# A change to a kernel

A Trainium2 kernel in raw Bass. Each change is traced through the code before it is run; then its result is given, and at the end why.

## The inputs

The reference program's inputs, by name, type and shape:

~~~text
x: float32 [16, 256, 1024]
ctx_2048: float32 [16, 256, 1024]
L0_attn_w_q: float32 [1024, 1024]
L0_attn_w_k: float32 [1024, 1024]
L0_attn_w_v: float32 [1024, 1024]
L0_attn_w_o: float32 [1024, 1024]
L0_ffn_A: float32 [8, 64, 1024]
L0_ffn_B: float32 [8, 1024, 64]
L0_ffn_Wr: float32 [8, 1024]
L0_ffn_br: float32 [8]
~~~

## The kernel

This version passes the check below. Parts that the changes do not touch are left out, as marked.

~~~python
from contextlib import ExitStack
import numpy as np
import concourse.bass as bass
from concourse import mybir
F32 = mybir.dt.float32
F16 = mybir.dt.float16
BF16 = mybir.dt.bfloat16
ALU = mybir.AluOpType
ACT = mybir.ActivationFunctionType
AX = mybir.AxisListType
P = 128
NB = 16
T = 256
NT = T // P
D = 1024
DT = D // P
H = 16
HD = D // H
NPAIR = H // 2
GROUP = 128
NG = D // GROUP
BANK = 512
# ... lines 23 to 26 left out
ER = E * R
ERT = ER // P
# ... lines 29 to 46 left out
def split_product(pe, out, lhs, rhs, n_tiles, part=None):
    for a in part or range(n_tiles):
        for k, (i, j) in enumerate(((0, 1), (1, 0), (0, 0))):
            last = pe.matmul(out, lhs(i, a), rhs(j, a), start=a == 0 and k == 0,
                             stop=a == n_tiles - 1 and k == 2)
    return last
# ... lines 53 to 64 left out
def masked_scores(dve, scores, least, bank, mask, done):
    for n, cols in enumerate((slice(0, P), slice(P, 3 * P))):
        dve.tensor_tensor_reduce(scores[:, cols], bank[:, cols], mask[:, cols], 1.0, NO_SCORE,
# ... lines 68 to 80 left out
def program(nc, x, ctx, w_q, w_k, w_v, w_o, A, B, Wr, br, rope_cos, rope_sin, out):
    scratch = nc.dram_tensor("after_self_attention", (NB, T, D), F32, kind="Internal").ap()
    with ExitStack() as st:
        def sb(name, shape, dt=F32):
            return st.enter_context(nc.sbuf_tensor(name, shape, dt))
        ident = sb("ident", [P, P])
        mask = sb("mask", [P, 3 * P])
        ps_j = [st.enter_context(nc.psum_tensor(f"ps_j{k}", [P, BANK], F32)) for k in range(NJ)]
        ps_s = [st.enter_context(nc.psum_tensor(f"ps_s{k}", [P, BANK], F32)) for k in range(2)]
        ps_t = [st.enter_context(nc.psum_tensor(f"ps_t{k}", [P, BANK], F32)) for k in range(2)]
        ps_o = st.enter_context(nc.psum_tensor("ps_o", [P, BANK], F32))
        banks = (ps_j, ps_s, ps_t, ps_o)
        consts = (ident, mask)
        with ExitStack() as st1:
            wT = [st1.enter_context(nc.sbuf_tensor(f"wT{m}", [P, 2, DT, D], F16))
                  for m in range(4)]
            early = [st1.enter_context(nc.sbuf_tensor(name, shape, F32)) for name, shape in
                     (("xin", [P, NT, D]), ("xres", [P, NT, D]), ("cos", [P, 2, T]),
# ... lines 99 to 104 left out
def weights(nc, consts, banks, wT, mats, early, early_from):
# ... lines 106 to 108 left out
    NS = 4
    with ExitStack() as st:
        def sb(name, shape, dt=F32):
            return st.enter_context(nc.sbuf_tensor(name, shape, dt))
        def sem(name):
            return st.enter_context(nc.semaphore(name))
        stage = sb("stage", [P, NS, D])
        above = sb("above", [P, NS, D], F16)
        below = sb("below", [P, NS, D], F16)
# ... lines 118 to 122 left out
        high = sb("high", [P, NS, NG], F16)
        low = sb("low", [P, NS, NG], F16)
# ... lines 125 to 140 left out
        def _(sp):
            for m in range(4):
                rows = mats[m].rearrange("(k p r) i -> k p r i", p=NS, r=P)
                with sp.Fori(0, DT // NS) as k:
                    for p in range(NS):
                        n = NS * k + (DT * m + p)
                        sp.wait_ge(compared, 2 * n + 2)
                        sp.dma_start(stage[:, p, :], rows[k, p]).then_inc(w_in[p], 16)
            for to, source in zip(early, early_from):
                sp.dma_start(to[:], source).then_inc(early_in, 16)
            sp.wait_ge(early_in, 16 * len(early))
        @block.gpsimd
        def _(pool):
# ... lines 154 to 156 left out
            for m in range(4):
                with pool.Fori(0, DT // NS) as k:
                    for u in range(NS):
                        n = NS * k + (DT * m + u)
                        pool.wait_ge(low_done, n + 1)
                        pool.tensor_tensor(
                            diag[:, u, 1], ident_16[:].unsqueeze(1).broadcast_to([P, NG, P]),
                            low[:, u, :].unsqueeze(2).broadcast_to([P, NG, P]), ALU.mult) \
# ... lines 165 to 169 left out
        def _(dve):
            dve.sem_inc(compared, 2 * NS)
            for m in range(4):
                with dve.Fori(0, DT // NS) as k:
                    for u in range(NS):
                        n = NS * k + (DT * m + u)
                        w = stage[:, u, :].rearrange("p (g i) -> p g i", g=NG)
                        dve.wait_ge(w_in[u], 16 * k + (16 * (DT // NS) * m + 16))
# ... lines 178 to 190 left out
                        dve.tensor_scalar(high[:, u, :], scale[:, u, :], W_SCALE, None,
                                          ALU.mult).then_inc(halved, 1)
                        dve.wait_ge(halved, 4 * n + 4)
                        dve.tensor_tensor(low[:, u, :], scaleW[:, u, :], high[:, u, :],
                                          ALU.subtract).then_inc(low_done, 1)
                        for j, (to, op) in enumerate(((above, ALU.is_gt), (below, ALU.is_lt))):
                            dve.tensor_tensor(
                                to[:, u, :].rearrange("p (g i) -> p g i", g=NG), w,
# ... lines 199 to 201 left out
        def _(act):
# ... lines 203 to 208 left out
            def keep(to, u, k, n):
                act.wait_ge(block_done, n + (NS + 1))
                for half in range(2):
                    for j in range(2):
                        act.activation(to[:, half, 4 * j:4 * j + 4, bass.ts(NS * k + u, P)],
# ... lines 214 to 218 left out
            for m in range(4):
                with act.Fori(0, DT // NS) as k:
                    for u in range(NS + 1):
                        if u < NS:
                            diagonals(u, NS * k + (DT * m + u))
                        if u > 0:
                            keep(wT[m], u - 1, k, NS * k + (DT * m + u - 1))
        @block.tensor
        def _(pe):
            pe.sem_inc(block_done, NS)
            for m in range(4):
                with pe.Fori(0, DT // NS) as k:
                    for u in range(NS):
                        n, p = NS * k + (DT * m + u), u % 2
# ... lines 233 to 242 left out
def self_attention(nc, consts, banks, wT, early, x, scratch):
    st = ExitStack()
    def sb(name, shape, dt=F32):
        return st.enter_context(nc.sbuf_tensor(name, shape, dt))
# ... lines 247 to 251 left out
    xT = sb("xT", [P, 2, DT, T], F16)
    y = sb("y", [P, NT, D])
    yT = sb("yT", [P, 2, DT, T], F16)
# ... lines 255 to 270 left out
    order = [("x", 0, k) for k in range(4)]
    for b in range(NB):
        order += [("qk", b, 0), ("v", b, 0), ("v", b, 1), ("v", b, 2), ("qk", b, 1), ("v", b, 3)]
        order += [("qk", b, s) for s in range(2, NPAIR)]
        order += [("o", b - 1, j) for j in range(3) if b > 0]
        order += [("x", b + 1, k) for k in range(3) if b + 1 < NB]
        order += [("o", b - 1, 3)] if b > 0 else []
        order += [("x", b + 1, 3)] if b + 1 < NB else []
        order += [("y", b, k) for k in range(4)]
    order += [("o", NB - 1, j) for j in range(4)]
    place = {c: n for n, c in enumerate(order)}
    def bank(c):
        return ps_j[place[c] % NJ]
    def ready(c):
        return place[c] + 1
    def halves_done(c):
        return len([o for o in order[:place[c] + 1] if o[0] in "xy"])
    with st:
        def sem(name):
            return st.enter_context(nc.semaphore(name))
# ... lines 291 to 294 left out
        j_ready = sem("j_ready")
# ... lines 296 to 318 left out
        def freed(c):
            if c[0] == "qk":
                return raw_done, NPAIR * c[1] + c[2] + 1
            k = place[c] % NJ
            return j_free[k], len([o for o in order[k:place[c] + 1:NJ] if o[0] != "qk"])
        @block.sync
        def _(sp):
            for b in range(NB):
                if b + 1 < NB:
                    sp.wait_ge(j_ready, ready(("x", b, 3)))
# ... lines 329 to 338 left out
                if b > 0:
                    sp.wait_ge(*freed(("o", b - 1, 3)))
# ... lines 341 to 343 left out
            for j in range(4):
                sp.wait_ge(*freed(("o", NB - 1, j)))
# ... lines 346 to 348 left out
        def _(pe):
            def claim(c):
                if place[c] >= NJ:
                    pe.wait_ge(*freed(order[place[c] - NJ]))
                return bank(c)
            def transposes(src, c):
                to = claim(c)
                for a in range(2):
                    for n in range(NT):
                        last = pe.transpose(to[:, bass.ts(a * NT + n, P)],
                                            src[:, n, bass.ts(2 * c[2] + a, P)], ident[:])
                last.then_inc(j_ready, 1)
            def values(b, j):
                to = claim(("v", b, j))
                split_product(pe, to[:], lambda i, a: xT[:, i, a, bass.ts(j // 2, P)],
                              lambda i, a: wvT[:, i, a, bass.ts(j % 2, BANK)], DT) \
                    .then_inc(j_ready, 1)
            def queries(b, s):
                split_product(pe, claim(("qk", b, s))[:, 0:T],
                              lambda i, a: wqT[:, i, a, bass.ts(s, P)],
                              lambda i, a: xT[:, i, a, :], DT)
            def keys(b, s):
                split_product(pe, bank(("qk", b, s))[:, T:2 * T],
                              lambda i, a: wkT[:, i, a, bass.ts(s, P)],
                              lambda i, a: xT[:, i, a, :], DT).then_inc(j_ready, 1)
            def out_product(to, j, part=None):
                n, half = j // 2, j % 2
                return split_product(pe, to[:], lambda i, a: yT[:, i, a, bass.ts(n, P)],
                                     lambda i, a: woT[:, i, a, bass.ts(half, BANK)], DT, part)
            def out_projection(b, j):
                out_product(claim(("o", b, j)), j).then_inc(j_ready, 1)
# ... lines 380 to 383 left out
            for k in range(4):
                pe.wait_ge(*freed(("x", 0, k)))
            for b in range(NB):
                for s in range(NPAIR + 2):
# ... lines 388 to 392 left out
                    elif b > 0 and s == NPAIR:
                        pe.wait_ge(*freed(("y", b - 1, 3)))
                        out_product(claim(("o", b - 1, 0)), 0, range(DT // 2))
# ... lines 396 to 407 left out
                    elif b > 0 and s == NPAIR:
                        out_product(bank(("o", b - 1, 0)), 0, range(DT // 2, DT)) \
                            .then_inc(j_ready, 1)
# ... lines 411 to 441 left out
                if b + 1 < NB:
                    pe.wait_ge(*freed(("x", b + 1, 3)))
            pe.wait_ge(*freed(("y", NB - 1, 3)))
# ... lines 445 to 447 left out
        def _(act):
            def high(dst, c):
                act.wait_ge(j_ready, ready(c))
                act.activation(dst[:, 0, 2 * c[2]:2 * c[2] + 2, :], bank(c)[:], ACT.Copy) \
                    .then_inc(hi_done, 1)
            def high_values(b, j):
                act.wait_ge(j_ready, ready(("v", b, j)))
                act.activation(v[:, 0, j // 2, bass.ts(j % 2, H // 2), 0:HD],
                               bank(("v", b, j))[:].rearrange("p (h d) -> p h d", d=HD),
                               ACT.Copy, scale=1.0 / W_SCALE).then_inc(v_hi, 1)
            for k in range(4):
                high(xT, ("x", 0, k))
            for b in range(NB):
                for s in range(NPAIR + 2):
# ... lines 462 to 469 left out
                    if s < NPAIR:
                        if NPAIR * b + s >= 2:
                            act.wait_ge(qk_done, NPAIR * b + s - 1)
                        act.wait_ge(j_ready, ready(("qk", b, s)))
                        act.activation(raw[:, s % 2].rearrange("p w n -> p (w n)"),
                                       bank(("qk", b, s))[:], ACT.Copy,
# ... lines 476 to 484 left out
                for k in range(4):
                    if b + 1 < NB:
                        high(xT, ("x", b + 1, k))
                for k in range(4):
                    high(yT, ("y", b, k))
# ... lines 490 to 508 left out
        def _(dve):
            def tile_stats(a):
                for j in range(2):
                    dve.bn_stats(stats[:, a, j, :], xin[:, a, bass.ts(j, BANK)]) \
                        .then_inc(ln_stat, 1)
            def norm_sums(b):
                dve.wait_ge(ln_stat, 7 * b + 4)
                dve.memset(nothing[:], 0.0)
                for a in range(NT):
                    dve.bn_aggr(mv[:, a, :], stats[:, a]).then_inc(ln_stat, 1)
                dve.wait_ge(ln_stat, 7 * b + 6)
                dve.tensor_scalar(rstd[:], mv[:, :, 1], LN_EPS, None, ALU.add).then_inc(ln_stat, 1)
            def norm_apply(b, tiles=range(NT)):
                dve.wait_ge(ln_pow, b + 1)
                for a in tiles:
                    dve.tensor_scalar(xin[:, a, :], xin[:, a, :], mv[:, a, 0:1], rstd[:, a:a + 1],
                                      ALU.subtract, ALU.mult).then_inc(ln_done, 1)
            def low(dst, c):
                a = slice(2 * c[2], 2 * c[2] + 2)
                dve.wait_ge(hi_done, halves_done(c))
                dve.tensor_tensor(dst[:, 1, a, :],
                                  bank(c)[:].rearrange("p (a n) -> p a n", a=2), dst[:, 0, a, :],
                                  ALU.subtract).then_inc(freed(c)[0], 1)
            def low_values(b, j):
# ... lines 533 to 535 left out
                dve.scalar_tensor_tensor(
                    v[:, 1, j // 2, heads, 0:HD],
                    bank(c)[:].rearrange("p (h d) -> p h d", d=HD),
                    1.0 / W_SCALE, v[:, 0, j // 2, heads, 0:HD],
                    ALU.mult, ALU.subtract).then_inc(freed(c)[0], 1)
            def add_projection(b, j):
                c = ("o", b, j)
                n, half = j // 2, j % 2
                z = xres[:, n, bass.ts(half, BANK)]
                dve.wait_ge(j_ready, ready(c))
                dve.scalar_tensor_tensor(z, bank(c)[:], 1.0 / W_SCALE, z,
                                         ALU.mult, ALU.add).then_inc(freed(c)[0], 1)
# ... lines 548 to 554 left out
            norm_sums(0)
            norm_apply(0)
            for k in range(4):
                low(xT, ("x", 0, k))
            for b in range(NB):
                for s in range(NPAIR + 2):
# ... lines 561 to 583 left out
                    if s >= 2:
# ... lines 585 to 587 left out
                        if t == 0 and b > 0:
                            dve.wait_ge(j_ready, ready(("y", b - 1, 3)))
# ... lines 590 to 594 left out
                    if b + 1 < NB:
# ... lines 596 to 598 left out
                        if s == 4:
                            tile_stats(1)
                            norm_sums(b + 1)
                        if s == 5:
                            norm_apply(b + 1, (0,))
                        if s == 6:
                            norm_apply(b + 1, (1,))
# ... lines 606 to 618 left out
                for k in range(4):
                    if k == 3 and b > 0:
                        add_projection(b - 1, 3)
                    if b + 1 < NB:
                        low(xT, ("x", b + 1, k))
                for k in range(4):
                    low(yT, ("y", b, k))
# ... lines 626 to 628 left out
def second_half(nc, consts, banks, A, B, Wr, br, scratch, ctx, out):
    ident, mask = consts
    ps_j, ps_s, ps_t, ps_ob = banks
    ps_o = ps_ob[:, 0:2 * NT * PVW].rearrange("p (e n d) -> p e n d", e=2, n=NT)
    st = ExitStack()
    def sb(name, shape, dt=F32):
        return st.enter_context(nc.sbuf_tensor(name, shape, dt))
    def sem(name):
        return st.enter_context(nc.semaphore(name))
    x_t = scratch.rearrange("b (n p) d -> b p n d", p=P)
    ctx_t = ctx.rearrange("b (n p) d -> b p n d", p=P)
# ... lines 640 to 651 stand in the diff
        norms += [("x", b - 1)] if b > 0 else []
        norms += [("q", b + 2)] if b + 2 < NB else []
    norm = {c: n for n, c in enumerate(norms)}
    NSTEP = NPAIR + 1
    with st:
        aT = sb("aT", [P, 2, DT, ER], F16)
        bT = sb("bT", [P, 2, ERT, D], F16)
        rT = sb("rT", [P, 2, DT, E], F16)
        bias = sb("bias", [P, E])
        rank_of = sb("rank_of", [P, E])
        kv = sb("kv", [P, NT, D])
        v = sb("v2", [P, 2, 2, NT, H, HD + 1], F16)
        kT = sb("kT", [P, 2, 2, DT, T], F16)
        qT = sb("qT", [P, 2, 2, DT, T], F16)
        x1 = sb("x1", [P, 2, NT, D])
# ... lines 667 to 673 stand in the diff
        hT = sb("hT", [P, 2, NT, ERT, P], F16)
        prob = sb("prob2", [P, 4, 3 * P])
        probT = sb("probT2", [P, 2, 2, 3 * P], F16)
        negmax = sb("negmax2", [P, 4, NT])
        rinv = sb("rinv2", [P, 2, NT])
        stats = sb("stats2", [P, NT, 2, 6])
        stats_x2 = sb("stats_x2", [P, NT, 2, 6])
        mv = sb("mv2", [P, NT, 2])
        rstd = sb("rstd2", [P, NT])
        nothing = sb("nothing2", [P, 1])
        minus_mean = sb("minus_mean", [P, NT])
        offset = sb("offset", [P, NT])
        minus_half = sb("minus_half2", [P, NT])
        logit = sb("logit", [P, NT, E])
        top = sb("top", [P, NT])
        gap = sb("gap", [P, NT, E])
        gexp = sb("gexp", [P, NT, E])
        rank = sb("rank", [P, NT, E])
        best = sb("best", [P, NT])
        total = sb("total", [P, NT])
        weight = sb("weight", [P, NT])
        onehot = sb("onehot", [P, NT, E])
        gate = sb("gate", [P, NT, E])
        ctx_in, x1_in, out_done = sem("ctx_in"), sem("x1_in"), sem("out_done")
        xn_in = sem("xn_in")
        j_ready = sem("j_ready2")
        j_free = [sem(f"j_free2_{k}") for k in range(NJ)]
        hi_done = sem("hi_done2")
        v_hi = sem("v_hi2")
        v_done = sem("v_done2")
        s_ready = sem("s_ready2")
        max_done = sem("max_done2")
        exp_done = sem("exp_done2")
        pT_ready = sem("pT_ready2")
        pT_hi = sem("pT_hi2")
        pT_done = sem("pT_done2")
# ... lines 710 to 719 left out
        zeroed = sem("zeroed2")
        block = st.enter_context(nc.Block())
        def bank(c):
            return ps_j[place[c] % NJ]
        def ready(c):
            return place[c] + 1
        def freed(c):
            return j_free[place[c] % NJ], place[c] // NJ + 1
        def halves_done(c):
# ... lines 729 to 734 stand in the diff
            sp.dma_start(xn[:], x_t[1]).then_inc(xn_in, 16)
            for b in range(NB):
                if b + 1 < NB:
                    if b > 0:
                        sp.wait_ge(x2_done, NPAIR * b)
                    sp.dma_start(x1[:, (b + 1) % 2], x_t[b + 1]).then_inc(x1_in, 16)
# ... lines 741 to 756 stand in the diff
            def claim(c):
                if place[c] >= NJ:
                    pe.wait_ge(*freed(order[place[c] - NJ]))
                return bank(c)
            def transposes(src, c):
                to = claim(c)
                for a in range(2):
                    for n in range(NT):
                        last = pe.transpose(to[:, bass.ts(a * NT + n, P)],
                                            src[:, n, bass.ts(2 * c[2] + a, P)], ident[:])
                last.then_inc(j_ready, 1)
            def logits(b):
                to = claim(("l", b, 0))
                for n in range(NT):
                    last = split_product(pe, to[:, bass.ts(n, E)],
# ... lines 772 to 788 stand in the diff
                    .then_inc(j_ready, 1)
            pe.wait_ge(zeroed, 5)
            for k in range(4):
                transposes(kv, ("k", 0, k))
            pe.wait_ge(ln_done, 2)
            for k in range(4):
                transposes(xn, ("q", 0, k))
            for k in range(1, 4):
                pe.wait_ge(*freed(("q", 0, k)))
            for b in range(NB):
                slot, f = b % 2, b - 1
                for s in range(NSTEP):
                    if s == 0 and b > 0:
                        pe.wait_ge(*freed(("k", b, 3)))
                    if s < NPAIR:
                        if H * b + 2 * s > 0:
                            pe.wait_ge(max_done, 2 * (H * b + 2 * s))
                        causal_scores(pe, ps_s, lambda i, r: qT[r, slot, i, s],
                                      lambda i, r: kT[r, slot, i, s], s_ready)
                    if s >= 1:
                        for e in range(2):
                            h = 2 * (s - 1) + e
                            pe.wait_ge(exp_done, H * b + h + 1)
                            for k in range(3):
# ... lines 813 to 818 stand in the diff
                        for k in (2 * s, 2 * s + 1):
                            transposes(xn, ("q", b + 1, k))
                    if f >= 0 and s == 2:
# ... lines 822 to 848 stand in the diff
                            pe.wait_ge(v_done, 2 * b + 2)
                        if NPAIR * b + t > 0:
                            pe.wait_ge(y_done, NPAIR * b + t)
                        for e in range(2):
                            pe.wait_ge(pT_done, H * b + 2 * t + e + 1)
                            last = weights_times_values(
                                pe, ps_o[:, e], lambda i, k: probT[:, e, i, bass.ts(k, P)],
# ... lines 856 to 872 stand in the diff
        def _(act):
            def high(dst, c):
                act.wait_ge(j_ready, ready(c))
                act.activation(dst, bank(c)[:], ACT.Copy, scale=-1.0 if c[0] == "k" else 1.0) \
                    .then_inc(hi_done, 1)
            def pair(k):
                return slice(2 * k, 2 * k + 2)
            def values(b):
                if b > 0:
                    act.wait_ge(ctx_in, 16 * b)
                for n in range(NT):
                    act.activation(v[:, b % 2, 0, n, :, 0:HD],
                                   kv[:, n].rearrange("p (h d) -> p h d", d=HD),
                                   ACT.Copy).then_inc(v_hi, 1)
            def norm_apply(dst, src, c):
                act.wait_ge(ln_pow, 2 * norm[c] + 2)
                for a in range(NT):
                    act.activation(dst[:, a, :], src[:, a, :], ACT.Identity,
                                   scale=rstd[:, a:a + 1], bias=offset[:, a:a + 1]) \
                        .then_inc(ln_done, 1)
# ... lines 893 to 895 left out
            norm_apply(xn, xn, ("q", 0))
            for k in range(4):
                high(kT[:, 0, 0, pair(k), :], ("k", 0, k))
            for k in range(4):
                high(qT[:, 0, 0, pair(k), :], ("q", 0, k))
            values(0)
            norm_apply(xn, xn, ("q", 1))
            for b in range(NB):
                f, nxt = b - 1, (b + 1) % 2
                for s in range(NSTEP):
                    if s >= 1:
                        for e in range(2):
# ... lines 908 to 944 stand in the diff
                        values(b + 1)
# ... lines 946 to 952 stand in the diff
            for n in range(NT):
                high(hT[:, 0, n], ("t", f, n))
        @block.gpsimd
        def _(pool):
            def reciprocal_root(c):
                n = norm[c]
                pool.wait_ge(ln_stat, 8 * n + 8)
                pool.tensor_tensor(rstd[:], rstd[:], minus_half[:], ALU.pow) \
                    .then_inc(ln_pow, 1)
# ... lines 962 to 964 left out
            def values(b):
                for n in range(NT):
                    pool.wait_ge(v_hi, 2 * b + n + 1)
                    pool.tensor_tensor(v[:, b % 2, 1, n, :, 0:HD],
                                       kv[:, n].rearrange("p (h d) -> p h d", d=HD),
                                       v[:, b % 2, 0, n, :, 0:HD], ALU.subtract) \
                        .then_inc(v_done, 1)
# ... lines 972 to 975 left out
            pool.wait_ge(zeroed, 5)
            reciprocal_root(("q", 0))
            values(0)
            reciprocal_root(("q", 1))
            for b in range(NB):
                if b > 0:
                    reciprocal_root(("x", b - 1))
                    pool.wait_ge(x1_in, 16 * b)
# ... lines 984 to 990 stand in the diff
                    if t == 2 and b + 2 < NB:
                        reciprocal_root(("q", b + 2))
            reciprocal_root(("x", NB - 1))
        @block.vector
        def _(dve):
            def half_stats(slot, j):
                for a in range(NT):
                    dve.bn_stats(stats_x2[:, a, j, :], x2[:, slot, a, bass.ts(j, BANK)]) \
                        .then_inc(ln_stat, 1)
            def tile_stats(a):
                for j in range(2):
                    dve.bn_stats(stats[:, a, j, :], xn[:, a, bass.ts(j, BANK)]) \
                        .then_inc(ln_stat, 1)
            def norm_sums(c, of, divisor=1.0):
                n = norm[c]
                if n > 0:
                    dve.wait_ge(ln_done, 2 * n)
                dve.wait_ge(ln_stat, 8 * n + 4)
                dve.memset(nothing[:], 0.0)
                for a in range(NT):
                    dve.bn_aggr(mv[:, a, :], of[:, a]).then_inc(ln_stat, 1)
                dve.wait_ge(ln_stat, 8 * n + 6)
                dve.tensor_scalar(rstd[:], mv[:, :, 1], LN_EPS, divisor * divisor, ALU.add,
                                  ALU.mult).then_inc(ln_stat, 1)
                dve.tensor_scalar(minus_mean[:], mv[:, :, 0], -1.0, None, ALU.mult) \
                    .then_inc(ln_stat, 1)
            def low(dst, hi, c):
                dve.wait_ge(hi_done, halves_done(c))
                src = bank(c)[:].rearrange("p (a n) -> p a n", a=hi.shape[1])
                if c[0] == "k":
                    dve.scalar_tensor_tensor(dst, src, -1.0, hi, ALU.mult, ALU.subtract) \
                        .then_inc(freed(c)[0], 1)
                else:
                    dve.tensor_tensor(dst, src, hi, ALU.subtract).then_inc(freed(c)[0], 1)
            def low_pair(to, c):
                a = slice(2 * c[2], 2 * c[2] + 2)
# ... lines 1027 to 1033 stand in the diff
            def gate_first(b):
                c = ("l", b, 0)
                dve.wait_ge(j_ready, ready(c))
                dve.scalar_tensor_tensor(
                    logit[:], bank(c)[:, 0:NT * E].rearrange("p (n e) -> p n e", n=NT),
                    1.0 / E_SCALE, bias[:].unsqueeze(1).broadcast_to([P, NT, E]),
                    ALU.mult, ALU.add).then_inc(freed(c)[0], 1)
                dve.wait_ge(*freed(c))
                dve.tensor_reduce(top[:], logit[:], AX.X, ALU.max).then_inc(gating, 1)
# ... lines 1043 to 1062 left out
            def gated(b, n):
                c = ("h", b, n)
                dve.wait_ge(j_ready, ready(c))
                if n == 0:
                    dve.wait_ge(gate_done, b + 1)
                dve.tensor_tensor(hg[:, n].rearrange("p (e r) -> p e r", e=E),
                                  bank(c)[:].rearrange("p (e r) -> p e r", e=E),
                                  gate[:, n].unsqueeze(2).broadcast_to([P, E, R]),
                                  ALU.mult).then_inc(freed(c)[0], 1)
            for a in range(NT):
                tile_stats(a)
            norm_sums(("q", 0), stats, HD ** 0.5)
            for k in range(4):
                low_pair(kT[:, 0], ("k", 0, k))
            for k in range(4):
                low_pair(qT[:, 0], ("q", 0, k))
# ... lines 1079 to 1081 left out
            norm_sums(("q", 1), stats, HD ** 0.5)
            for b in range(NB):
                f, nxt = b - 1, (b + 1) % 2
                for s in range(NSTEP):
                    if s < NPAIR:
                        for e in range(2):
                            h = 2 * s + e
                            dve.wait_ge(s_ready, H * b + h + 1)
                            masked_scores(dve, prob[:, h % 4], negmax[:, h % 4], ps_s[e], mask,
                                          max_done)
                    if s >= 1:
                        for e in range(2):
                            dve.wait_ge(pT_hi, H * b + 2 * (s - 1) + e + 1)
                            dve.tensor_tensor(probT[:, e, 1, :], ps_t[e][:, 0:3 * P],
                                              probT[:, e, 0, :], ALU.subtract) \
# ... lines 1097 to 1153 stand in the diff
            gate_second(f)
            gated(f, 0)
            gated(f, 1)
            for n in range(NT):
                low(hT[:, 1, n], hT[:, 0, n], ("t", f, n))
            for j in range(4):
                add_expert_out(f, j)
def expert_weights(nc, ident, ps, aT, bT, rT, bias, rank_of, A, B, Wr, br, early):
    with ExitStack() as st:
        a_in = st.enter_context(nc.sbuf_tensor("a_in", [P, ERT, D], F32))
        b_in = st.enter_context(nc.sbuf_tensor("b_in", [P, DT, ER], F32))
        r_in = st.enter_context(nc.sbuf_tensor("r_in", [E, D], F32))
# ... lines 1166 to 1172 left out
        def place(c):
            if c < 2 * ERT:
                k, j = c // 2, c % 2
                return [aT[:, i, 4 * j:4 * j + 4, bass.ts(k, P)] for i in range(2)]
            if c < 2 * ERT + DT:
                return [bT[:, i, :, bass.ts(c - 2 * ERT, P)] for i in range(2)]
            return [rT[:, i] for i in range(2)]
        def product(c):
            n = DT * E if c == 2 * ERT + DT else BANK
            return ps[c % NJ][:, 0:n].rearrange("p (a n) -> p a n", a=DT if n < BANK else 4)
        @block.sync
        def _(sp):
# ... lines 1185 to 1187 left out
            for k in range(DT):
# ... lines 1189 to 1193 left out
            for to, source in early:
                sp.dma_start(to, source).then_inc(early_in, 16)
# ... lines 1196 to 1202 left out
        def _(pe):
            for c in range(2 * ERT + DT + 1):
# ... lines 1205 to 1213 left out
                elif c < 2 * ERT + DT:
                    if c == 2 * ERT:
                        pe.wait_ge(loaded[0], 16 * DT)
# ... lines 1217 to 1219 left out
                else:
                    pe.wait_ge(loaded[1], 16)
                    for a in range(DT):
# ... lines 1223 to 1226 left out
        def _(act):
            for c in range(2 * ERT + DT + 1):
# ... lines 1229 to 1232 left out
        def _(dve):
            for c in range(2 * ERT + DT + 1):
# ... lines 1235 to 1248 left out
def kernel(**inputs):
# ... lines 1250 to 1257 left out
    out = nc.dram_tensor("out", (NB, T, D), F32, kind="ExternalOutput").ap()
# ... lines 1259 to 1261 left out
~~~

## The check

Each version is built for the chip and then run in the instruction-level simulator with its race detector on. The run must end, and the outputs must be finite and agree with the reference within bounds. A version can fail by a data race, a semaphore race, a deadlock, NaN or inf, wrong values, a read of memory that it has not written, or a refusal by the build. The simulator fills memory that was never written with NaN and refuses most reads of bytes that still belong to an earlier tile. The race detector takes semaphore waits and drains, with what follows from them, as order. Queue order serves between TensorE's matmuls and transposes, except in the row-tile case below; on another engine it does not order a compute instruction's write after an earlier compute instruction's read, whatever the distance. It also counts as data races, when nothing orders them, two engines on one PSUM bank and 32-partition quadrant, reads included; two matmuls from different row tiles of one tiling mode into one bank and quadrant; and two Pool instructions in which different Q7 cores both read or both write the same 16 partitions, the cores being counted from each operand's start partition. A wait on an engine's compute instruction covers its earlier compute instructions. Most reads of SBUF or PSUM bytes last written under another tensor's name are refused, padding included.

## Change 1, to the kernel above

~~~diff
--- before.py
+++ after.py
@@ -640,12 +640,19 @@
     out_t = out.rearrange("b (n p) d -> b p n d", p=P)
     order = [("k", 0, k) for k in range(4)] + [("q", 0, k) for k in range(4)]
     for b in range(NB + 1):
-        order += [("q", b + 1, k) for k in range(4) if b + 1 < NB]
-        order += [("x", b - 1, k) for k in range(4) if b > 0]
-        order += [("l", b - 1, 0), ("h", b - 1, 0), ("h", b - 1, 1), ("t", b - 1, 0),
-                  ("t", b - 1, 1)] if b > 0 else []
-        order += [("k", b + 1, k) for k in range(4) if b + 1 < NB]
-        order += [("e", b - 1, j) for j in range(4) if b > 0]
+        f, nxt = b - 1, b + 1 < NB
+        order += [("e", f - 1, 2)] if f >= 1 else []
+        order += [("q", b + 1, k) for k in range(2) if nxt]
+        order += [("e", f - 1, 3)] if f >= 1 else []
+        order += [("q", b + 1, k) for k in range(2, 4) if nxt]
+        order += [("x", f, k) for k in range(4) if f >= 0]
+        order += [("k", b + 1, k) for k in range(2) if nxt]
+        order += [("l", f, 0), ("h", f, 0)] if f >= 0 else []
+        order += [("k", b + 1, 2)] if nxt else []
+        order += [("h", f, 1)] if f >= 0 else []
+        order += [("k", b + 1, 3)] if nxt else []
+        order += [("t", f, 0), ("t", f, 1), ("e", f, 0), ("e", f, 1)] if f >= 0 else []
+    order += [("e", NB - 1, 2), ("e", NB - 1, 3)]
     place = {c: n for n, c in enumerate(order)}
     norms = [("q", 0), ("q", 1)]
     for b in range(NB + 1):
@@ -667,7 +674,7 @@
         xn = sb("xn", [P, NT, D])
         expert_weights(nc, ident, ps_j, aT, bT, rT, bias, rank_of, A, B, Wr, br,
                        ((kv[:], ctx_t[0]), (xn[:], x_t[0]), (x1[:, 0], x_t[0])))
-        x2 = sb("x2", [P, 2, NT, D])
+        x2 = sb("x2", [P, 3, NT, D])
         x3 = sb("x3", [P, NT, D])
         x3T = sb("x3T", [P, 2, DT, T], F16)
         hg = sb("hg", [P, NT, ER])
@@ -729,6 +736,10 @@
             return len([o for o in order[:place[c] + 1] if o[0] in "kqxt"])
         @block.sync
         def _(sp):
+            def store(b):
+                for j in range(4):
+                    sp.wait_ge(*freed(("e", b, j)))
+                sp.dma_start(out_t[b], x2[:, b % 3]).then_inc(out_done, 16)
             sp.wait_ge(v_done, 2)
             sp.dma_start(kv[:], ctx_t[1]).then_inc(ctx_in, 16)
             sp.wait_ge(j_ready, ready(("q", 0, 3)))
@@ -741,16 +752,14 @@
                 if b + 2 < NB:
                     sp.wait_ge(j_ready, ready(("q", b + 1, 3)))
                     sp.dma_start(xn[:], x_t[b + 2]).then_inc(xn_in, 16)
+                if b >= 2:
+                    store(b - 2)
+                if b + 2 < NB:
                     sp.wait_ge(j_ready, ready(("k", b + 1, 3)))
                     sp.wait_ge(v_done, 2 * b + 4)
                     sp.dma_start(kv[:], ctx_t[b + 2]).then_inc(ctx_in, 16)
-                if b > 0:
-                    for j in range(4):
-                        sp.wait_ge(*freed(("e", b - 1, j)))
-                    sp.dma_start(out_t[b - 1], x2[:, (b - 1) % 2]).then_inc(out_done, 16)
-            for j in range(4):
-                sp.wait_ge(*freed(("e", NB - 1, j)))
-            sp.dma_start(out_t[NB - 1], x2[:, (NB - 1) % 2]).then_inc(out_done, 16)
+            store(NB - 2)
+            store(NB - 1)
             sp.wait_ge(out_done, 16 * NB)
         @block.tensor
         def _(pe):
@@ -772,17 +781,22 @@
                                          lambda i, a: x3T[:, i, a, bass.ts(n, P)],
                                          lambda i, a: rT[:, i, a, :], DT)
                 last.then_inc(j_ready, 1)
-            def hidden(b, n):
-                to = claim(("h", b, n))
-                split_product(pe, to[:], lambda i, a: x3T[:, i, a, bass.ts(n, P)],
-                              lambda i, a: aT[:, i, a, :], DT).then_inc(j_ready, 1)
+            def hidden_product(to, n, part=None):
+                return split_product(pe, to[:], lambda i, a: x3T[:, i, a, bass.ts(n, P)],
+                                     lambda i, a: aT[:, i, a, :], DT, part)
+            def hidden_first(b, n):
+                hidden_product(claim(("h", b, n)), n, range(DT // 2))
+            def hidden_second(b, n):
+                hidden_product(bank(("h", b, n)), n, range(DT // 2, DT)).then_inc(j_ready, 1)
             def hidden_transposes(b, n):
+                pe.wait_ge(*freed(("h", b, n)))
                 to = claim(("t", b, n))
                 for a in range(ERT):
                     last = pe.transpose(to[:, bass.ts(a, P)], hg[:, n, bass.ts(a, P)], ident[:])
                 last.then_inc(j_ready, 1)
             def expert_out(b, j):
                 n, half = j // 2, j % 2
+                pe.wait_ge(*freed(("t", b, n)))
                 to = claim(("e", b, j))
                 split_product(pe, to[:], lambda i, a: hT[:, i, n, a, :],
                               lambda i, a: bT[:, i, a, bass.ts(half, BANK)], ERT) \
@@ -813,6 +827,8 @@
                                 last = pe.transpose(ps_t[e][:, bass.ts(k, P)],
                                                     prob[:, h % 4, bass.ts(k, P)], ident[:])
                             last.then_inc(pT_ready, 1)
+                    if f >= 1 and s <= 1:
+                        expert_out(f - 1, 2 + s)
                     if b + 1 < NB and s <= 1:
                         if s == 0:
                             pe.wait_ge(ln_done, 2 * norm["q", b + 1] + 2)
@@ -822,27 +838,23 @@
                         pe.wait_ge(ln_done, 2 * norm["x", f] + 2)
                         for k in range(4):
                             transposes(x3, ("x", f, k))
+                    if b + 1 < NB and s == 2:
+                        pe.wait_ge(ctx_in, 16 * (b + 1))
+                        for k in range(2):
+                            transposes(kv, ("k", b + 1, k))
                     if f >= 0 and s == 3:
                         pe.wait_ge(*freed(("x", f, 3)))
                         logits(f)
-                        hidden(f, 0)
-                    if f >= 0 and s == 4:
-                        hidden(f, 1)
-                    if f >= 0 and s == 5:
-                        pe.wait_ge(*freed(("h", f, 1)))
-                        for n in range(NT):
-                            hidden_transposes(f, n)
-                    if b + 1 < NB and s in (5, 6):
-                        if s == 5:
-                            pe.wait_ge(v_done, 2 * b + 4)
-                        for k in (2 * s - 10, 2 * s - 9):
-                            transposes(kv, ("k", b + 1, k))
-                    if f >= 0 and s >= 6:
-                        if s == 6:
-                            pe.wait_ge(*freed(("t", f, 1)))
-                        expert_out(f, s - 6)
-                        if s == 8:
-                            expert_out(f, 3)
+                    if f >= 0 and s in (3, 5):
+                        hidden_first(f, s // 5)
+                    if f >= 0 and s in (4, 6):
+                        hidden_second(f, s // 6)
+                    if b + 1 < NB and s in (4, 5):
+                        transposes(kv, ("k", b + 1, s - 2))
+                    if f >= 0 and s in (6, 7):
+                        hidden_transposes(f, s - 6)
+                    if f >= 0 and s >= 7:
+                        expert_out(f, s - 7)
                     if s >= 1:
                         t = s - 1
                         if t == 0:
@@ -856,17 +868,18 @@
                                 v[:, slot], 2 * t + e)
                         last.then_inc(o_ready, 1)
             f = NB - 1
+            for j in (2, 3):
+                expert_out(f - 1, j)
             pe.wait_ge(ln_done, 2 * norm["x", f] + 2)
             for k in range(4):
                 transposes(x3, ("x", f, k))
             pe.wait_ge(*freed(("x", f, 3)))
             logits(f)
-            hidden(f, 0)
-            hidden(f, 1)
-            pe.wait_ge(*freed(("h", f, 1)))
+            for n in range(NT):
+                hidden_first(f, n)
+                hidden_second(f, n)
             for n in range(NT):
                 hidden_transposes(f, n)
-            pe.wait_ge(*freed(("t", f, 1)))
             for j in range(4):
                 expert_out(f, j)
         @block.scalar
@@ -908,37 +921,30 @@
                             act.wait_ge(pT_ready, H * b + 2 * (s - 1) + e + 1)
                             act.activation(probT[:, e, 0, :], ps_t[e][:, 0:3 * P], ACT.Copy) \
                                 .then_inc(pT_hi, 1)
-                    if b + 1 < NB and s == 1:
-                        high(qT[:, nxt, 0, pair(2), :], ("q", b + 1, 2))
+                    if b + 1 < NB and s <= 1:
+                        high(qT[:, nxt, 0, pair(2 * s), :], ("q", b + 1, 2 * s))
                     if f >= 0 and s == 2:
                         high(x3T[:, 0, pair(0), :], ("x", f, 0))
-                    if f >= 0 and s == 5:
-                        high(hT[:, 0, 0], ("t", f, 0))
-                    if b + 1 < NB and s == 6:
-                        high(kT[:, nxt, 0, pair(2), :], ("k", b + 1, 2))
                     if s < NPAIR:
                         for e in range(2):
                             h = 2 * s + e
                             act.wait_ge(max_done, 2 * (H * b + h) + 2)
                             exponentials(act, prob[:, h % 4], negmax[:, h % 4]) \
                                 .then_inc(exp_done, 1)
-                    if b + 1 < NB and s == 0:
-                        for k in (0, 1):
-                            high(qT[:, nxt, 0, pair(k), :], ("q", b + 1, k))
-                    if b + 1 < NB and s == 1:
-                        high(qT[:, nxt, 0, pair(3), :], ("q", b + 1, 3))
+                    if b + 1 < NB and s <= 1:
+                        high(qT[:, nxt, 0, pair(2 * s + 1), :], ("q", b + 1, 2 * s + 1))
                     if f >= 0 and s == 2:
                         for k in (1, 2, 3):
                             high(x3T[:, 0, pair(k), :], ("x", f, k))
-                    if f >= 0 and s == 5:
-                        high(hT[:, 0, 1], ("t", f, 1))
-                    if b + 1 < NB and s == 5:
+                    if b + 1 < NB and s == 2:
                         for k in (0, 1):
                             high(kT[:, nxt, 0, pair(k), :], ("k", b + 1, k))
-                    if b + 1 < NB and s == 6:
-                        high(kT[:, nxt, 0, pair(3), :], ("k", b + 1, 3))
+                    if b + 1 < NB and s in (4, 5):
+                        high(kT[:, nxt, 0, pair(s - 2), :], ("k", b + 1, s - 2))
+                    if f >= 0 and s in (6, 7):
+                        high(hT[:, 0, s - 6], ("t", f, s - 6))
                     if f >= 0 and s == 1:
-                        norm_apply(x3, x2[:, f % 2], ("x", f))
+                        norm_apply(x3, x2[:, f % 3], ("x", f))
                     if f >= 0 and s == 3:
                         gate_exp(f)
                     if b + 1 < NB and s == 3:
@@ -946,7 +952,7 @@
                     if b + 2 < NB and s == 5:
                         norm_apply(xn, xn, ("q", b + 2))
             f = NB - 1
-            norm_apply(x3, x2[:, f % 2], ("x", f))
+            norm_apply(x3, x2[:, f % 3], ("x", f))
             for k in range(4):
                 high(x3T[:, 0, pair(k), :], ("x", f, k))
             gate_exp(f)
@@ -984,7 +990,7 @@
                 for t in range(NPAIR):
                     pool.wait_ge(y_done, NPAIR * b + t + 1)
                     pair = bass.ts(t, P)
-                    pool.tensor_tensor(x2[:, b % 2, :, pair], x2[:, b % 2, :, pair],
+                    pool.tensor_tensor(x2[:, b % 3, :, pair], x2[:, b % 3, :, pair],
                                        x1[:, b % 2, :, pair], ALU.add).then_inc(x2_done, 1)
                     if t == 1 and b + 1 < NB:
                         values(b + 1)
@@ -1027,7 +1033,7 @@
                 low(to[:, 1, a, :], to[:, 0, a, :], c)
             def add_expert_out(b, j):
                 c = ("e", b, j)
-                z = x2[:, b % 2, j // 2, bass.ts(j % 2, BANK)]
+                z = x2[:, b % 3, j // 2, bass.ts(j % 2, BANK)]
                 dve.wait_ge(j_ready, ready(c))
                 dve.scalar_tensor_tensor(z, bank(c)[:], 1.0 / (E_SCALE * R), z,
                                          ALU.mult, ALU.add).then_inc(freed(c)[0], 1)
@@ -1097,57 +1103,59 @@
                                 .then_inc(pT_done, 1)
                     if f >= 0 and s == 0:
                         dve.wait_ge(x2_done, NPAIR * b)
-                        half_stats(f % 2, 1)
+                        half_stats(f % 3, 1)
+                        norm_sums(("x", f), stats_x2)
+                    if f >= 1 and s <= 1:
+                        add_expert_out(f - 1, 2 + s)
                     if b + 1 < NB and s <= 1:
                         for k in (2 * s, 2 * s + 1):
                             low_pair(qT[:, nxt], ("q", b + 1, k))
-                    if f >= 0 and s == 0:
-                        norm_sums(("x", f), stats_x2)
                     if f >= 0 and s == 2:
                         for k in range(4):
                             low_pair(x3T, ("x", f, k))
+                    if b + 1 < NB and s == 2:
+                        for k in range(2):
+                            low_pair(kT[:, nxt], ("k", b + 1, k))
                     if f >= 0 and s == 3:
                         gate_first(f)
                         gate_second(f)
                     if b + 2 < NB and s == 3:
                         dve.wait_ge(xn_in, 16 * (b + 2))
                         tile_stats(0)
-                    if f >= 0 and s == 3:
+                    if f >= 0 and s == 4:
                         gated(f, 0)
+                    if b + 1 < NB and s in (4, 5):
+                        low_pair(kT[:, nxt], ("k", b + 1, s - 2))
                     if b + 2 < NB and s == 4:
                         tile_stats(1)
                         norm_sums(("q", b + 2), stats, HD ** 0.5)
-                    if f >= 0 and s == 4:
+                    if f >= 0 and s == 6:
                         gated(f, 1)
-                    if f >= 0 and s == 5:
-                        for n in range(NT):
-                            low(hT[:, 1, n], hT[:, 0, n], ("t", f, n))
-                    if b + 1 < NB and s in (5, 6):
-                        for k in (2 * s - 10, 2 * s - 9):
-                            low_pair(kT[:, nxt], ("k", b + 1, k))
-                    if f >= 0 and s >= 6:
-                        add_expert_out(f, s - 6)
-                        if s == 8:
-                            add_expert_out(f, 3)
+                    if f >= 0 and s in (6, 7):
+                        low(hT[:, 1, s - 6], hT[:, 0, s - 6], ("t", f, s - 6))
+                    if f >= 0 and s >= 7:
+                        add_expert_out(f, s - 7)
                     if s >= 1:
                         t = s - 1
                         dve.wait_ge(o_ready, NPAIR * b + t + 1)
                         dve.reciprocal(rinv[:], ps_o[:, :, :, HD]).then_inc(recip_done, 1)
-                        if t == 0 and b > 1:
-                            dve.wait_ge(out_done, 16 * (b - 1))
+                        if t == 0 and b > 2:
+                            dve.wait_ge(out_done, 16 * (b - 2))
                         dve.wait_ge(recip_done, NPAIR * b + t + 1)
                         dve.tensor_tensor(
-                            x2[:, b % 2, :, bass.ts(t, P)].rearrange("p n (e d) -> p e n d", e=2),
+                            x2[:, b % 3, :, bass.ts(t, P)].rearrange("p n (e d) -> p e n d", e=2),
                             ps_o[:, :, :, 0:HD],
                             rinv[:].unsqueeze(3).broadcast_to([P, 2, NT, HD]),
                             ALU.mult).then_inc(y_done, 1)
                     if s == 7:
                         dve.wait_ge(x2_done, NPAIR * b + NPAIR // 2)
-                        half_stats(b % 2, 0)
+                        half_stats(b % 3, 0)
             f = NB - 1
             dve.wait_ge(x2_done, NPAIR * NB)
-            half_stats(f % 2, 1)
+            half_stats(f % 3, 1)
             norm_sums(("x", f), stats_x2)
+            for j in (2, 3):
+                add_expert_out(f - 1, j)
             for k in range(4):
                 low_pair(x3T, ("x", f, k))
             gate_first(f)
~~~

### Trace

1. Hunks, in order.
- `order`: e(f-1,2/3) moves to the start of the next trip; k goes between x, l and h; e(NB-1,2/3) goes last. Places, banks, `ready`, `freed` and `halves_done` change.
- `x2`: 2 slots become 3.
- SP: `store(b)` helper; `store(b - 2)` before the kv load; two stores after the loop.
- PE helpers: hidden split into two parts; waits on freed h and t move inside the transposes and expert products.
- PE loop: e at s=0,1,7,8; k at s=2,4,5; l at 3; h at 3 to 6; t at 6,7. The k wait becomes `ctx_in`.
- PE tail follows.
- ACT: `high` calls move; `x2[f % 3]`.
- Pool and `add_expert_out`: `b % 3`.
- DVE loop and tail: the same moves; `norm_sums` goes earlier; the `out_done` wait is b-2 for b>2.

2. Do PE increments of `j_ready` follow `order`? Middle trip, f=b-1: s=0 gives e2,q0,q1; s=1 e3,q2,q3; s=2 x0..x3,k0,k1; s=3 l and the first half of h0; s=4 the end of h0, then k2. These match. At s=5 `hidden_first` claims h1 without an increment, then `transposes(kv, ("k", b + 1, 3))` increments. At s=6 `hidden_second` increments. The list has h1 before k3, so these two increments are swapped. Then t0; s=7 t1,e0; s=8 e1. The swap is followed next.

3. Can DVE read bank h1 half finished? `gated(f, 1)` waits for ready(h1), which k3's transposes already reach. But ready(k3) is reached only by the end of h1. ACT at s=5 runs `high(... ("k", b + 1, 3))` on ready(k3), and DVE at s=5 runs `low_pair(... k3)` on the `hi_done` of that copy. DVE takes `gated(f, 1)` at s=6, after that wait. So h1 end → ACT → DVE low → gated is ordered by semaphores. The early count is harmless. On the last trip no k exists, and the increments are l,h0,h1 in list order.

4. Does that delay make a cycle? ACT at s=5 blocks after its exponentials until PE reaches `hidden_second` at s=6. Before it PE needs: t=4's `pT_done` (DVE s=5, before the low), `y_done` 8b+4 (DVE s=4), `max_done` 2(16b+12) (DVE s=5 masked scores, first in that step), and `exp_done` for heads 10 and 11 (ACT s=5, before the copy). None sits behind the blocked copy. No cycle.

5. Claims. Eight PSUM banks less `ps_s`, `ps_t` and `ps_o` suggest NJ=3, though its line is left out. Middle trip with 3: q0←e0, q1←e1 (DVE s=7,8 of the trip before), e3←e2 (DVE s=0), q2←q0, q3←q1, x0←e3 (DVE s=1), x1←q2, x2←q3, x3←x0, k0←x1, k1←x2, l←x3, h0←k0, k2←k1, h1←l (s=3), k3←h0 (s=4), t0←k2, t1←h1 (s=6), e0←k3, e1←t0, next e2←t1. Each releaser stands earlier in DVE's program, or in the same step ahead of its need. DVE's k3-before-h1 touches adjacent places, hence different banks, so each bank's `j_free` count stays in place order.

6. ACT now waits for q0 (s=0), q2 (s=1) and x0 (s=2) before its exponentials. PE reaches those on the exponentials of s-1: `exp_done` H*b+h+1 with h=2(s-1)+e. q0's `ln_done` came from ACT at s=5 of the previous trip. q2 needs q0 freed by DVE s=0, after ACT's s=0 copies. DVE at s=0 first waits `x2_done` 8b, which Pool reaches from y of the trip before. All close. ACT's copies run q0..3, x0..3, k0..3, t0, t1, as `halves_done` counts.

7. Split accumulation in h: `start=a == 0 and k == 0` only in the first part, `stop` at a=7. Between the parts PE writes other banks. The Trainium skill's PSUM page says a first matmul clears bits only in its own bank and quadrants, so the partial sum in h1's bank survives. x3T is rewritten only after the next trip's x transposes, later on PE.

8. kv. Transposes of k(b+1) wait `ctx_in` 16(b+1). First trip: 16, the load of ctx_t[1]. b=7: 128, loaded in SP trip 6. The overwrite waits ready(k,b+1,3), reached after k3, and `v_done` 2b+4 for the ACT and Pool reads. The removed PE wait on 2b+4 guarded data that `ctx_in` now guards; the value products keep `pe.wait_ge(v_done, 2 * b + 2)`. kT[nxt] is written at s=2 from transposes queued behind all scores of b-1; the next trip waits freed(k,b,3), and DVE's earlier lows are covered.

9. hg, hT. t0 waits freed(h0), t1 freed(h1); e0 and e1 freed(t0), e2 and e3 freed(t1). ACT overwrites hT only after new t increments, which PE issues after the old e3. hg's new writes follow lows that depended on the old transposes. Closed.

10. x2 slots. Trip b writes b%3, adds e2,e3 into (b-2)%3 at s=0,1 and e0,e1 into (b-1)%3 at s=7,8. ACT reads (b-1)%3 at s=1. All distinct where concurrent. Each `bass.ts(t, P)` of a slot is written before it is read. `norm_sums` now precedes the q lows; its `ln_done` 2n is met by the q(b+1) norm, and its statistics are closed by `ln_stat`.

11. `out_done`. At b=3 DVE waits 16, store(0). SP issues store(1) once e(1,3) is freed, which DVE does earlier in that same s=1. Can store(1)'s increments meet the wait? No SP wait lies between the two stores, so strictly both may be in flight; the DMA page warns about a shared semaphore of this kind. Store(0) was issued about a trip earlier, and both go out on the SP queue. The form already exists at `x1_in`: SP issues x1[b+1] on `x2_done` 8b while Pool's wait for 16*b may still be pending, with load b not waited for by anyone. That version passes the check, so the detector evidently accepts in-order issue of increments from one queue there. This does not prove chip safety and remains the open risk.

12. Stores: the loop gives 0..13, then 14 and 15; the total `16 * NB` agrees. SP's store in trip b waits only for DVE s=0,1 of that trip, after the xn load is issued, so DVE s=3 is fed. The kv load behind it is needed only next trip.

13. Tail: PE e(14,2), e(14,3), x, l, h0, h1, t0, t1, e0..e3 equals the list's end. DVE adds e2,e3 after `norm_sums`, then the x lows; x1←e2 closes. Growth is 8 KiB per partition; printed tiles with ER=512 come to about 175 KiB, well below the 208 KiB that the SBUF page gives.

14. Forecast: a pass. The riskiest access is DVE's read of bank h1 under a count met early, closed by `low_pair(kT[:, nxt], ("k", b + 1, s - 2))` in the step before. The remaining doubt is the shared `out_done`, a semaphore race if the detector is stricter there than on `x1_in`.

Verdict before the run: it passes the check (chance of passing: 75 in 100).

### Result

The version failed with a semaphore race.

~~~text
SemaphoreRace: DVE (I-37280) waits for semaphore $159 out_done >= 16, which can be met by SP (I-25024) (incremented it to 16) and also by SP (I-25036) (incremented it to 32): on hardware the wait may pass after either.
~~~

## Trying a fix

Step 11 found this fault: DVE's `out_done >= 16` is its wait in trip 3, I-25024 is store(0) and I-25036 is store(1). A repair must order each store's increment after the previous store's completion; `store` does so for every pair, the two after the loop included.

~~~diff
--- before.py
+++ after.py
@@ -740,4 +740,6 @@
                 for j in range(4):
                     sp.wait_ge(*freed(("e", b, j)))
+                if b > 0:
+                    sp.wait_ge(out_done, 16 * b)
                 sp.dma_start(out_t[b], x2[:, b % 3]).then_inc(out_done, 16)
             sp.wait_ge(v_done, 2)
~~~

Before store(b), SP now waits for the 16 * b increments of stores 0 to b-1, so no later increment can stand in for one that DVE counts. Those stores are already issued and need nothing further from SP, so no cycle arises. No count or space total changes. What remains is a fault hidden behind this one, for instance on the reordered banks or on `x1_in`, which keeps its old form. Chance of passing: 88 in 100.

The patched version passed the check.

The run confirms that one wait before the issue of each store after store(0) satisfies the check; the patched version was not run on a chip. It cures the fault and gives up the overlap of consecutive stores. "A repair must order each store's increment after the previous store's completion" is false: moving DVE's `out_done` wait ahead of `add_expert_out(f - 1, 2 + s)` would serve too, by the order in the code (not run). The two stores after the loop race with no DVE wait.

## Why change 1 failed

The deciding rule is that an increment which a wait does not count, but which can stand in for one that it counts, has to come after that wait, or after the increments it counts. The Trainium skill's DMA page warns that two in-flight DMAs sharing a semaphore can fill a count together.

In the passing kernel DVE waited at s=1, while store(b-1) needed e(b-1,3), added at s=8. In change 1 store(b-2) needs e(b-2,3), which DVE adds at s=1 ahead of its wait for store(b-3), so the increments of store(b-2) are ordered neither after that wait nor after those of store(b-3).

On a chip DVE could overwrite slot 0 while part of store(0) is still reading it (not run).

The trace in hindsight. Step 11 went wrong. It set out the right pair, then discounted the warning because "the detector evidently accepts in-order issue of increments from one queue there". Its "No SP wait lies between the two stores" is also false: SP waits on `v_done` and `x2_done` do lie there, but none of them waits for store(0).

The inference came from `x1_in`, a different sequence. There `sp.dma_start(xn[:], x_t[b + 2])` follows the x1 load, and DVE waits on `xn_in` at s=3 before the `x2_done` that releases the next x1 load. Nothing comparable lies between store(0) and store(1). That this is why the checker accepts `x1_in` is only likely, and the DMA page says completion is not FIFO per issuing engine. "About a trip earlier" is timing, not order.

Comparing the old wait at s=1 with the old release at s=8, against the new release at s=1 ahead of the wait, would have shown the lost order. Step 14 then kept this only as a doubt and ranked bank h1 above it.

To carry over. When two DMAs increment one semaphore and a wait counts only the first, check that the second's increments are ordered after that wait or after the first's increments. If they are ordered after neither, move the wait ahead of what releases the second, make the second's issue wait for the first's completion, or give each slot its own completion semaphore.
